# A change to a kernel

A Trainium2 kernel in Tile. Each change is traced through the code before it is run; then its result is given, and at the end why.

## The inputs

The reference program's inputs, by name, type and shape:

~~~text
L0_attn_x: float32 [4, 2048, 512]
L0_attn_ln_g: float32 [512]
L0_attn_ln_b: float32 [512]
L0_attn_W_qkv: float32 [512, 1536]
L0_attn_b_qkv: float32 [1536]
L0_attn_W_gate: float32 [512, 512]
L0_attn_b_gate: float32 [512]
L0_attn_W_proj: float32 [512, 512]
L0_attn_b_proj: float32 [512]
L0_ffn_U1: float32 [512, 128]
L0_ffn_V1: float32 [128, 2048]
L0_ffn_b1: float32 [2048]
L0_ffn_U2: float32 [2048, 128]
L0_ffn_V2: float32 [128, 512]
L0_ffn_b2: float32 [512]
~~~

## The kernel

This version passes the check below.

~~~python
from contextlib import ExitStack
import concourse.bass as bass
import concourse.tile as tile
from concourse import mybir
from concourse._compat import with_exitstack
from concourse.masks import make_identity, make_upper_triangular
F32 = mybir.dt.float32
I32 = mybir.dt.int32
AF = mybir.ActivationFunctionType
ALU = mybir.AluOpType
AX = mybir.AxisListType
P = 128
EPS = 1e-5
@with_exitstack
def tile_linear_attention_block(
    ctx: ExitStack,
    tc: tile.TileContext,
    x: bass.AP,
    ln_g: bass.AP,
    ln_b: bass.AP,
    w_qkv: bass.AP,
    b_qkv: bass.AP,
    w_gate: bass.AP,
    b_gate: bass.AP,
    w_proj: bass.AP,
    b_proj: bass.AP,
    u1: bass.AP,
    v1: bass.AP,
    b1: bass.AP,
    u2: bass.AP,
    v2: bass.AP,
    b2: bass.AP,
    out: bass.AP,
):
    nc = tc.nc
    B, T, D = x.shape
    DH = 32
    H = D // DH
    NK = D // P
    HG = P // DH
    FF = v1.shape[1]
    NF = FF // P
    R = u1.shape[1]
    NJ = 4
    NP = 2
    BT = NP * P
    NC = B * T // P
    SEQ = T // P
    assert D == 512 and R == P and T % (NJ * P) == 0
    xf = x.flatten_outer_dims()
    of = out.flatten_outer_dims()
    const = ctx.enter_context(tc.tile_pool(name="const", bufs=1))
    xp = ctx.enter_context(tc.tile_pool(name="xp", bufs=12))
    work = ctx.enter_context(tc.tile_pool(name="work", bufs=1))
    psum = ctx.enter_context(tc.tile_pool(name="psum", bufs=1, space=bass.MemoryType.PSUM))
    dram = ctx.enter_context(tc.tile_pool(name="dram", bufs=1, space=bass.MemoryType.DRAM))
    def bank(name):
        return psum.tile([P, 512], F32, tag="bank", bufs=6, name=name)
    x_of = {}
    def load_x(c):
        t = xp.tile([P, D], F32, tag="x", name=f"x_{c}")
        nc.sync.dma_start(t, xf[bass.ts(c, P), :])
        x_of[c] = t
    def columns(src, n, name, queue):
        t = const.tile([P, n], F32, tag=name, name=name)
        queue.dma_start(t, src.rearrange("(k p) -> p k", p=P))
        return t
    def weights(src, name):
        k, n = src.shape[0] // P, src.shape[1]
        t = const.tile([P, k, n], F32, tag=name, name=name)
        step = max(1, k // 4)
        pieces = []
        for c in range(0, k, step):
            pieces.append(
                lambda c=c: nc.sync.dma_start(
                    t[:, c : c + step, :],
                    src[c * P : (c + step) * P, :].rearrange("(k p) n -> p k n", p=P),
                )
            )
        return t, pieces
    def load(pieces):
        for piece in pieces:
            piece()
    def row(src, tag, bufs, name, queue):
        t = work.tile([1, D], F32, tag=tag, bufs=bufs, name=name)
        queue.dma_start(t, src.unsqueeze(0))
        return t
    load_x(0)
    bg_one = row(b_gate, "a", 4, "bg_one", nc.scalar)
    bp_one = row(b_proj, "oT", 1, "bp_one", nc.scalar)
    b2_one = row(b2, "back", 1, "b2_one", nc.scalar)
    b_col = columns(ln_b, NK, "b_col", nc.scalar)
    g_col = columns(ln_g, NK, "g_col", nc.scalar)
    B11, B21, B22, T4, T1, T2, T3 = range(7)
    B12 = T3
    NH = NK // 2
    wgv = const.tile([P, 7, NH, D], F32, tag="wgv", name="wgv")
    wqk = const.tile([P, 7, NH, D], F32, tag="wqk", name="wqk")
    def load_half(t, slot, src, half, col):
        for k in range(NH):
            at = (half * NH + k) * P
            nc.sync.dma_start(t[:, slot, k, :], src[at : at + P, col : col + D])
    load_half(wgv, B11, w_gate, 0, 0)
    load_half(wgv, B21, w_gate, 1, 0)
    for c in range(1, NJ):
        load_x(c)
    load_half(wgv, B12, w_qkv, 0, 2 * D)
    load_half(wgv, B22, w_qkv, 1, 2 * D)
    load_half(wqk, B11, w_qkv, 0, 0)
    load_half(wqk, B21, w_qkv, 1, 0)
    bqkv_one = [row(b_qkv[bass.ts(n, D)], "a", 4, f"bqkv_one_{n}", nc.sync) for n in range(3)]
    load_half(wqk, B12, w_qkv, 0, D)
    load_half(wqk, B22, w_qkv, 1, D)
    for c in range(NJ, 2 * NJ):
        load_x(c)
    wp, pieces = weights(w_proj, "wp")
    load(pieces)
    b1_col = columns(b1, NF, "b1_col", nc.sync)
    u1_sb, pieces = weights(u1, "u1_sb")
    load(pieces)
    v1_sb, pieces = weights(v1, "v1_sb")
    load(pieces)
    u2_sb, pieces = weights(u2, "u2_sb")
    load(pieces)
    v2_sb, pieces = weights(v2, "v2_sb")
    load(pieces)
    def rows(t, slots):
        return [t[:, slot, k, :] for slot in slots for k in range(NH)]
    rows_of = [rows(wqk, (B11, B21)), rows(wqk, (B12, B22)), rows(wgv, (B12, B22))]
    rows_gate = rows(wgv, (B11, B21))
    ident = const.tile([P, P], F32, tag="ident", name="ident")
    make_identity(nc, ident)
    causal = const.tile([P, P], F32, tag="causal", name="causal")
    make_upper_triangular(nc, causal, val=1.0, diag=True)
    keep = const.tile([P, NK, P + 1], F32, tag="keep", name="keep")
    nc.gpsimd.memset(keep, 1.0)
    nc.gpsimd.memset(keep[:, :, 0:1], 0.0)
    eps_col = const.tile([P, 1], F32, tag="eps_col", name="eps_col")
    nc.gpsimd.memset(eps_col, EPS)
    first_root = const.tile([P, 1], F32, tag="first_root", name="first_root")
    nc.scalar.activation(first_root, eps_col, AF.Sqrt)
    def new_moments(name):
        return work.tile([P, NJ, nc.vector.BN_AGGR_DIM], F32, tag="mv", bufs=5, name=name)
    def moments(src, mv, j):
        st = work.tile([P, nc.vector.BN_STATS_DIM], F32, tag="st", bufs=3, name="st")
        nc.vector.bn_stats(st, src)
        nc.vector.bn_aggr(mv[:, j, :], st)
    def inverse_root(v, tag, name):
        n = v.shape[-1]
        sd = work.tile([P, 2 * NJ], F32, tag="sd", bufs=2, name=f"sd_{name}")[:, 0:n]
        nc.scalar.activation(sd, v, AF.Sqrt)
        rs = work.tile([P, 2 * NJ], F32, tag=tag, bufs=5, name=f"{tag}_{name}")[:, 0:n]
        nc.vector.reciprocal(rs, sd)
        return rs
    def inverse_root_by_steps(v, tag, name):
        n = v.shape[-1]
        rs = work.tile([P, 2 * NJ], F32, tag=tag, bufs=5, name=f"{tag}_{name}")[:, 0:n]
        nc.gpsimd.tensor_scalar(
            rs.bitcast(I32), v.bitcast(I32), -0.5, float(0x5F3759DF), ALU.mult, ALU.add
        )
        t = work.tile([P, 2 * NJ], F32, tag="newton_t", name=f"newton_t_{name}")[:, 0:n]
        for _ in range(3):
            nc.gpsimd.tensor_mul(t, rs, rs)
            nc.gpsimd.tensor_mul(t, t, v)
            nc.gpsimd.tensor_scalar(t, t, -0.5, 1.5, ALU.mult, ALU.add)
            nc.gpsimd.tensor_mul(rs, rs, t)
        return rs
    def variances(n, name):
        return work.tile([P, 2 * NJ], F32, tag="newton_v", bufs=2, name=f"v_{name}")[:, 0:n]
    def normalizer(mean, rs, name, engine):
        n = rs.shape[-1]
        shift = work.tile([P, NJ], F32, tag="shift", bufs=6, name=f"shift_{name}")[:, 0:n]
        engine.tensor_mul(shift, mean, rs)
        engine.tensor_scalar_mul(shift, shift, -1.0)
        return rs, shift
    def normalized(src, norm, j, name):
        t = work.tile([P, D], F32, tag="xn", bufs=2, name=name)
        rs, shift = norm
        nc.scalar.activation(
            t, src, AF.Identity, scale=rs[:, j : j + 1], bias=shift[:, j : j + 1]
        )
        return t
    def features_first(src, name):
        ps = bank(name)
        for k in range(NK):
            nc.tensor.transpose(ps[:, bass.ts(k, P)], src[:, bass.ts(k, P)], ident)
        return ps.rearrange("p (g t) -> p g t", t=P)
    NQ = P // DH
    def blocks(src, name):
        st = work.tile([P, NQ, NK, DH], F32, tag="blocks", bufs=3, name=f"blocks_{name}")
        nc.vector.transpose(
            st.rearrange("p j k t -> p k j t"), src.rearrange("p (k j m) -> p k j m", k=NK, m=DH)
        )
        return st
    back = []
    def transfers_back():
        while back:
            back.pop(0)()
    def turned_in_quarters(src, to, name):
        st = blocks(src, name)
        dr = dram.tile([P, NQ, P], F32, tag="dr", bufs=6, name=f"dr_{name}")
        nc.sync.dma_start(dr, st.rearrange("p j k t -> p j (k t)"))
        transfers_back()
        def read():
            for i in range(NQ):
                nc.sync.dma_start(
                    to[:, i].rearrange("p k t -> p (k t)"),
                    dr[i * DH : (i + 1) * DH].rearrange("m j f -> j m f"),
                )
        back.append(read)
    features = []
    def features_back():
        while features:
            features.pop(0)()
    def turned(src, new_tile, name):
        st = blocks(src, name)
        dr = dram.tile([DH, NQ, NK, NQ, DH], F32, tag="drn", bufs=2, name=f"drn_{name}")
        for i in range(NQ):
            nc.sync.dma_start(
                dr[:, :, :, i, :].rearrange("m j k t -> m (j k) t"),
                st[i * DH : (i + 1) * DH].rearrange("m j k t -> m (j k) t"),
            )
        features.append(
            lambda: nc.sync.dma_start(
                new_tile().rearrange("p k t -> p (k t)"),
                dr.rearrange("m j k i t -> j m (k i t)"),
            )
        )
    first_norm = {}
    def first_norm_factors(chunks, mv):
        n = len(chunks)
        at = slice(chunks[0] % NJ, chunks[-1] % NJ + 1)
        name = str(chunks[0])
        inverse, engine = inverse_root_by_steps, nc.gpsimd
        if chunks[0] < 2 * NJ:
            inverse, engine = inverse_root, nc.vector
        v = variances(2 * n, name)
        engine.tensor_scalar_add(v[:, 0:n], mv[:, at, 1], EPS)
        engine.tensor_scalar(v[:, n:], mv[:, at, 1], 1.0 + EPS, EPS * EPS, ALU.mult, ALU.add)
        rs = inverse(v, "rs_o", name)
        norm = normalizer(mv[:, at, 0], rs[:, n:], f"o{name}", engine)
        back = work.tile([P, NJ], F32, tag="unscale", bufs=2, name=f"unscale_{name}")[:, 0:n]
        engine.tensor_mul(back, rs[:, 0:n], rs[:, n:])
        engine.tensor_mul(back, back, v[:, n:])
        for n, c in enumerate(chunks):
            first_norm[c] = norm, n, back[:, n : n + 1]
    xlT_of = {}
    def normalize_chunk(c):
        norm, n, _ = first_norm[c]
        xl = normalized(x_of[c], norm, n, f"xl_{c}")
        def new_tile():
            if c not in xlT_of:
                xlT_of[c] = work.tile([P, NK, P], F32, tag="xlT", bufs=2, name=f"xlT_{c}")
            return xlT_of[c]
        if c >= NJ:
            return lambda: turned(xl, new_tile, f"xl_{c}")
        return lambda: nc.scalar.copy(new_tile(), features_first(xl, f"ps_xl_{c}"))
    def project(c, w, name):
        ps = bank(name)
        for k in range(NK):
            nc.tensor.matmul(
                ps, xlT_of[c][:, k, :], w[k], start=(k == 0), stop=(k == NK - 1)
            )
        return ps
    def temp(name):
        return work.tile([P, D], F32, tag="tmp", bufs=5, name=name)
    def gate_of(c):
        ps = project(c, rows_gate, f"ps_g_{c}")
        gate = new_gate(c)
        gate_input(c, gate, ps)
        return gate
    def new_gate(c):
        return work.tile([P, D], F32, tag="gate", bufs=2, name=f"gate_{c}")
    def gate_input(c, gate, product):
        nc.vector.scalar_tensor_tensor(gate, product, first_norm[c][2], bg_row, ALU.mult, ALU.add)
    def sigmoid_of(c, gate):
        total = work.tile([P, 1], F32, tag="total", bufs=NJ, name=f"total_{c}")
        nc.scalar.activation(gate, gate, AF.Sigmoid, accum_out=total)
        rg = work.tile([P, 1], F32, tag="rg", bufs=NJ, name=f"rg_{c}")
        return total, rg
    def gate_factor(total, rg):
        nc.vector.tensor_scalar(rg, total, 1.0 / D, EPS, ALU.mult, ALU.add)
        nc.vector.reciprocal(rg, rg)
    def combinations(c):
        a, b = xlT_of[c], xlT_of[c + 1]
        s = work.tile([P, 4, NH, P], F32, tag="combos", name=f"combos_{c}")
        lo, hi = slice(0, NH), slice(NH, NK)
        nc.gpsimd.tensor_add(s[:, 0], b[:, lo], b[:, hi])
        nc.gpsimd.tensor_sub(s[:, 1], s[:, 0], a[:, lo])
        nc.gpsimd.tensor_sub(s[:, 2], a[:, lo], b[:, lo])
        nc.gpsimd.tensor_sub(s[:, 3], a[:, hi], s[:, 1])
        return s
    def half_product(ps, stationary, w, slot, more=False):
        for k in range(NH):
            nc.tensor.matmul(
                ps,
                stationary[:, k, :],
                w[:, slot, k, :],
                start=(k == 0 and not more),
                stop=(k == NH - 1),
                skip_group_check=True,
            )
    def gates_and_values(c, s, meanwhile):
        a, b = xlT_of[c], xlT_of[c + 1]
        lo, hi = slice(0, NH), slice(NH, NK)
        ps1 = bank(f"ps_g_{c}")
        half_product(ps1, a[:, lo], wgv, B11)
        t1 = temp(f"g1_{c}")
        nc.scalar.copy(t1, ps1)
        ps2 = bank(f"ps_gu_{c}")
        half_product(ps2, s[:, 1], wgv, T2)
        u2 = temp(f"gu2_{c}")
        nc.vector.tensor_add(u2, ps2, t1)
        ps5 = bank(f"ps_g_{c + 1}")
        half_product(ps5, s[:, 2], wgv, T3)
        u3 = temp(f"gu3_{c}")
        nc.vector.tensor_add(u3, ps5, u2)
        meanwhile()
        half_product(ps1, a[:, hi], wgv, B21, more=True)
        g0 = new_gate(c)
        gate_input(c, g0, ps1)
        done = [sigmoid_of(c, g0)]
        half_product(ps5, b[:, hi], wgv, T4, more=True)
        g1 = new_gate(c + 1)
        nc.vector.tensor_add(g1, ps5, u2)
        gate_input(c + 1, g1, g1)
        done.append(sigmoid_of(c + 1, g1))
        loaded = work.tile([P, 1], F32, tag="loaded", name=f"loaded_{c}")
        nc.scalar.activation(loaded, eps_col, AF.Gelu_apprx_tanh)
        ps3 = bank(f"ps_gt_{c}")
        half_product(ps3, s[:, 0], wgv, T1)
        t5 = temp(f"g5_{c}")
        nc.vector.tensor_add(t5, ps3, bqkv_row[:, 2 * D : 3 * D])
        v0 = new_values(c)
        nc.gpsimd.tensor_add(v0, u2, t5)
        ps4 = bank(f"ps_v_{c}")
        half_product(ps4, s[:, 3], wgv, B22)
        v1 = new_values(c + 1)
        nc.gpsimd.tensor_add(v1, u3, t5)
        nc.vector.tensor_add(v0, ps4, v0)
        for n, g in enumerate((g0, g1)):
            gate_factor(*done[n])
            gates[c + n] = g, done[n][1]
        values[c], values[c + 1] = v0, v1
    def queries_and_keys(c, s, meanwhile):
        a, b = xlT_of[c], xlT_of[c + 1]
        bq, bkq = bqkv_row[:, 0:D], bqkv_row[:, D : 2 * D]
        def half(ps, stationary, slot, more=False):
            half_product(ps, stationary, wqk, slot, more)
        def square(c, n, t):
            gate, rg = gates[c]
            nc.vector.scalar_tensor_tensor(t, t, 0.0, gate, ALU.max, ALU.mult)
            if n == 0:
                nc.scalar.activation(t, t, AF.Square, scale=rg)
                nc.scalar.activation(t, t, AF.Identity, bias=eps_col)
                return t
            sq = work.tile([P, D], F32, tag="k", bufs=3, name=f"k_{c}")
            nc.scalar.activation(sq, t, AF.Square, scale=rg)
            return sq
        ps1 = bank(f"ps_q_{c}")
        half(ps1, a[:, 0:NH], B11)
        t1 = temp(f"t1_{c}")
        nc.vector.tensor_add(t1, ps1, bq)
        ps2 = bank(f"ps_u2_{c}")
        half(ps2, s[:, 1], T2)
        u2 = temp(f"u2_{c}")
        nc.vector.tensor_add(u2, ps2, t1)
        half(ps1, a[:, NH:NK], B21, more=True)
        nc.vector.tensor_add(t1, ps1, bq)
        q0 = square(c, 0, t1)
        ps3 = bank(f"ps_t5_{c}")
        half(ps3, s[:, 0], T1)
        t5 = temp(f"t5_{c}")
        nc.vector.tensor_add(t5, ps3, bkq)
        u4 = temp(f"u4_{c}")
        nc.gpsimd.tensor_add(u4, u2, t5)
        qT0 = turn_queries(c, q0)
        ps5 = bank(f"ps_q_{c + 1}")
        half(ps5, s[:, 2], T3)
        u3 = temp(f"u3_{c}")
        nc.vector.tensor_add(u3, ps5, u2)
        meanwhile()
        ps4 = bank(f"ps_k_{c}")
        half(ps4, s[:, 3], B22)
        nc.vector.tensor_add(u4, ps4, u4)
        k0 = square(c, 1, u4)
        nc.gpsimd.tensor_add(u3, u3, t5)
        half(ps5, b[:, NH:NK], T4, more=True)
        kq0 = turn_keys(c, k0)
        nc.vector.tensor_add(u2, ps5, u2)
        q1 = square(c + 1, 0, u2)
        k1 = square(c + 1, 1, u3)
        transfers_back()
        def second():
            qT1 = turn_queries(c + 1, q1)
            kq1 = turn_keys(c + 1, k1)
            pairs[c + 1] = k1, qT1, kq1
        pairs[c] = k0, qT0, kq0
        return second
    def values_of(c):
        ps = project(c, rows_of[2], f"ps_v_{c}")
        values[c] = v = new_values(c)
        nc.vector.tensor_add(v, ps, bqkv_row[:, 2 * D : 3 * D])
    def new_values(c):
        return work.tile([P, D], F32, tag="v", bufs=3, name=f"v_{c}")
    state = {"S": None, "sums": None, "bank": None}
    def turn_queries(c, q):
        qT = work.tile([P, NQ, NK, DH], F32, tag="qT", bufs=3, name=f"qT_{c}")
        turned_in_quarters(q, qT, f"q_{c}")
        return qT
    def turn_keys(c, k):
        t = work.tile([P, NQ, NK, DH], F32, tag="kq", bufs=2, name=f"kq_{c}")
        turned_in_quarters(k, t, f"k_{c}")
        nc.gpsimd.tensor_scalar_add(k, k, EPS)
        return t
    def new_keys(c):
        kT = work.tile([P, NK, P + 1], F32, tag="kT", bufs=2, name=f"kT_{c}")
        if c % SEQ == 0:
            nc.gpsimd.memset(kT[:, :, 0:1], 0.0)
        else:
            nc.gpsimd.tensor_copy(kT[:, :, 0:1], state["sums"][:, :, P : P + 1])
        return kT
    def keys_of(kT, kq):
        nc.scalar.activation(
            kT[:, :, 1 : P + 1].rearrange("p k (i t) -> p k i t", t=DH),
            kq.rearrange("p i k t -> p k i t"),
            AF.Identity,
            bias=eps_col,
        )
    def sums_of(c, kT, qT):
        sums = work.tile([P, NK, P + 1], F32, tag="sums", name=f"sums_{c}")
        flat = "p g t -> p (g t)"
        nc.vector.tensor_tensor_scan(
            sums.rearrange(flat),
            keep.rearrange(flat),
            kT.rearrange(flat),
            0.0,
            ALU.mult,
            ALU.add,
        )
        state["sums"] = sums
        qs = work.tile([P, NK, P], F32, tag="qsum", name=f"qsum_{c}")
        nc.gpsimd.tensor_mul(
            qs.rearrange("p k (i t) -> p k i t", t=DH),
            qT.rearrange("p i k t -> p k i t"),
            sums[:, :, 1 : P + 1].rearrange("p k (i t) -> p k i t", t=DH),
        )
        return qs
    def scores_of(c, qT, kT):
        ps = [bank(f"ps_a_{c}_{r}") for r in range(HG)]
        for g in range(NK):
            for r in range(HG):
                rows = slice(r * DH, (r + 1) * DH)
                nc.tensor.matmul(
                    ps[r][:, bass.ts(g, P)],
                    kT[rows, g, 1 : P + 1],
                    qT[rows, :, g, :],
                    start=True,
                    stop=True,
                )
        scores = []
        for r in range(HG):
            a = work.tile([P, NK, P], F32, tag="a", bufs=4, name=f"a_{c}_{r}")
            nc.vector.tensor_tensor(
                a,
                ps[r].rearrange("p (g t) -> p g t", t=P),
                causal.unsqueeze(1).to_broadcast([P, NK, P]),
                ALU.mult,
            )
            scores.append(a)
        return scores
    def inverse_denominators(c, qs):
        back = work.tile([P, NK, P], F32, tag="back", name=f"back_{c}")
        nc.vector.transpose(back.rearrange("p g t -> p (g t)"), qs.rearrange("p g t -> p (g t)"))
        den = work.tile([P, H], F32, tag="den", bufs=2, name=f"den_{c}")
        nc.vector.reduce_sum(den, back.rearrange("p g (r d) -> p (g r) d", d=DH), axis=AX.X)
        nc.vector.tensor_scalar_add(den, den, EPS)
        nc.vector.reciprocal(den, den)
        inv = work.tile([P, NK, P], F32, tag="back", name=f"inv_{c}")
        nc.vector.transpose(
            inv.rearrange("p g t -> p (g t)"), den.unsqueeze(2).to_broadcast([P, H, DH])
        )
        return inv
    def weighted(c, scores, qT, k, v, inv):
        S = state["S"]
        first = c % SEQ == 0
        num = bank(f"ps_n_{c}")
        if not first:
            for g in range(NK):
                for r in range(HG):
                    rows = slice(r * DH, (r + 1) * DH)
                    nc.tensor.matmul(
                        num[rows, bass.ts(g, P)],
                        S[rows, g, :],
                        qT[rows, :, g, :],
                        start=(g == 0),
                        stop=False,
                        skip_group_check=True,
                    )
        for g in range(NK):
            for r in range(HG):
                h = g * HG + r
                nc.tensor.matmul(
                    num[r * DH : (r + 1) * DH, bass.ts(g, P)],
                    v[:, h * DH : (h + 1) * DH],
                    scores[r][:, g, :],
                    start=first and g == 0,
                    stop=True,
                    skip_group_check=True,
                )
        oT = work.tile([P, NK, P], F32, tag="oT", name=f"oT_{c}")
        nc.vector.tensor_tensor(oT, num.rearrange("p (g t) -> p g t", t=P), inv, ALU.mult)
        if c % SEQ != SEQ - 1:
            if first:
                state["bank"] = psum.tile([P, 512], F32, tag="S", name=f"ps_S_{c}")
            for g in range(NK):
                for r in range(HG):
                    h = slice((g * HG + r) * DH, (g * HG + r + 1) * DH)
                    nc.tensor.matmul(
                        state["bank"][r * DH : (r + 1) * DH, bass.ts(g, DH)],
                        k[:, h],
                        v[:, h],
                        start=first and g == 0,
                        stop=True,
                        skip_group_check=True,
                    )
            new = work.tile([P, NK, DH], F32, tag="S", bufs=2, name=f"S_{c}")
            nc.vector.tensor_copy(
                new, state["bank"][:, 0 : NK * DH].rearrange("p (g e) -> p g e", e=DH)
            )
            state["S"] = new
        return oT
    def project_out(c, oT, mv):
        ps = bank(f"ps_p_{c}")
        for g in range(NK):
            nc.tensor.matmul(ps, oT[:, g, :], wp[:, g, :], start=(g == 0), stop=(g == NK - 1))
        xt = x_of[c]
        nc.vector.tensor_add(xt, ps, xt)
        moments(xt, mv, c % NJ)
    x2T_of = {}
    def second_norm(chunks, mv):
        at = slice(chunks[0] % NJ, chunks[-1] % NJ + 1)
        name = str(chunks[0])
        v = variances(len(chunks), f"f{name}")
        nc.gpsimd.tensor_scalar_add(v, mv[:, at, 1], EPS)
        rs = inverse_root_by_steps(v, "rs_f", name)
        norm = normalizer(mv[:, at, 0], rs, f"f{name}", nc.gpsimd)
        def normalize(n, c):
            b, j = divmod(c, NP)
            if b not in x2T_of:
                x2T_of[b] = work.tile([P, NP, NQ, NK, DH], F32, tag="x2T", name=f"x2T_{b}")
            xt = x_of[c]
            x2 = normalized(xt, norm, n, f"x2_{c}")
            nc.gpsimd.tensor_add(xt, xt, b2_row)
            to = x2T_of[b][:, j]
            if c < NC - 1:
                turned_in_quarters(x2, to, f"x2_{c}")
                return None
            return lambda: nc.scalar.copy(
                to.rearrange("p i k t -> p k i t"),
                features_first(x2, f"ps_x2_{c}").rearrange("p k (i t) -> p k i t", t=DH),
            )
        return [lambda n=n, c=c: normalize(n, c) for n, c in enumerate(chunks)]
    def feed_forward(b):
        x2T = x2T_of.pop(b)
        held = {"h": {}}
        def down():
            ps = bank(f"ps_P_{b}")[:, 0:BT]
            for k in range(NK):
                nc.tensor.matmul(
                    ps,
                    u1_sb[:, k, :],
                    x2T[:, :, :, k, :].rearrange("p j i t -> p (j i) t"),
                    start=(k == 0),
                    stop=(k == NK - 1),
                )
            if b < NC // NP - 1:
                held["p"] = work.tile([P, BT], F32, tag="pT", name=f"pT_{b}")
            else:
                held["p"] = temp(f"pT_{b}")[:, 0:BT]
            nc.vector.tensor_copy(held["p"], ps)
        def hidden(f):
            ps = bank(f"ps_h_{b}_{f}")[:, 0:BT]
            nc.tensor.matmul(ps, v1_sb[:, 0, bass.ts(f, P)], held["p"], start=True, stop=True)
            h = work.tile([P, BT], F32, tag="h", bufs=3, name=f"h_{b}_{f}")
            nc.scalar.activation(h, ps, AF.Gelu_apprx_tanh, bias=b1_col[:, f : f + 1])
            held["h"][f] = h
        def gather(f):
            nc.tensor.matmul(
                held["q"], u2_sb[:, f, :], held["h"].pop(f), start=(f == 0), stop=(f == NF - 1)
            )
        def both(f):
            if f < NF:
                hidden(f)
            if f == 2:
                held["q"] = psum.tile([P, 512], F32, tag="acc", name=f"ps_Q_{b}")[:, 0:BT]
            if f >= 2:
                gather(f - 2)
            if f == NF + 1:
                held["qs"] = work.tile([P, BT], F32, tag="pT", name=f"qs_{b}")
                nc.vector.tensor_copy(held["qs"], held["q"])
        def up(j):
            c = b * NP + j
            ps = bank(f"ps_u_{c}")
            nc.tensor.matmul(ps, held["qs"][:, bass.ts(j, P)], v2_sb[:, 0, :], start=True, stop=True)
            xt = x_of.pop(c)
            nc.vector.tensor_add(xt, ps, xt)
            nc.sync.dma_start(of[bass.ts(c, P), :], xt)
        return (
            [down]
            + [lambda f=f: both(f) for f in range(NF + 2)]
            + [lambda j=j: up(j) for j in range(NP)]
        )
    rest = []
    def pump(n):
        for _ in range(min(n, len(rest))):
            rest.pop(0)()
    ones = keep[:, 0, 1 : P + 1]
    bg_row = const.tile([P, D], F32, tag="bg_row", name="bg_row")
    bqkv_row = const.tile([P, 3 * D], F32, tag="bqkv_row", name="bqkv_row")
    bp_row = const.tile([P, D], F32, tag="bp_row", name="bp_row")
    b2_row = const.tile([P, D], F32, tag="b2_row", name="b2_row")
    def spread(to, one, name):
        ps = bank(name)
        nc.tensor.matmul(ps, ones[0:1, :], one, start=True, stop=True)
        return lambda: nc.scalar.copy(to, ps)
    offsets = {}
    def offset_terms(n):
        t = offsets[n] = temp(f"offset_{n}")
        nc.vector.tensor_scalar_mul(t, rows_of[n][0], b_col[:, 0:1])
        for k in range(1, NK):
            nc.vector.scalar_tensor_tensor(
                t, rows_of[n][k], b_col[:, k : k + 1], t, ALU.mult, ALU.add
            )
        nc.vector.tensor_add(t[0:1, :], t[0:1, :], bqkv_one[n])
    def gain_in_weights(n, engine):
        for k in range(NK):
            w, gain = rows_of[n][k], g_col[:, k : k + 1]
            if engine is nc.scalar:
                engine.activation(w, w, AF.Copy, scale=gain)
            else:
                engine.tensor_scalar_mul(w, w, gain)
    def offset_sum(n):
        cols = slice(n * D, (n + 1) * D)
        ps = bank(f"ps_b_{n}")
        nc.tensor.matmul(ps, ones, offsets.pop(n), start=True, stop=True)
        if n == 1:
            nc.vector.tensor_sub(bqkv_row[:, cols], ps, bqkv_row[:, 0:D])
        else:
            nc.scalar.copy(bqkv_row[:, cols], ps)
    ctx.enter_context(tc.manual_schedule())
    mv_first = mv_second = None
    gates, values = {}, {}
    pairs = {}
    keys = {}
    combos = {}
    waiting = []
    def combine(c):
        combos[c] = combinations(c)
    def first_moments(n):
        nonlocal mv_first
        if n >= NC:
            return
        if n % NJ == 0:
            mv_first = new_moments(f"mv_{n // NJ}")
        moments(x_of[n], mv_first, n % NJ)
        if n % NJ == NJ - 1:
            first_norm_factors(range(n + 1 - NJ, n + 1), mv_first)
    def new_keys_in_step(c):
        kT = new_keys(c)
        keys_of(kT, pairs[c][2])
        keys[c] = kT, None
    def sums_and_products(c):
        if c not in keys:
            new_keys_in_step(c)
        kT = keys[c][0]
        keys[c] = kT, sums_of(c, kT, pairs[c][1])
    def scores_in_step(e):
        return scores_of(e, pairs[e][1], keys[e][0])
    def denominators_in_step(e):
        nc.gpsimd.tensor_add(x_of[e], x_of[e], bp_row)
        return inverse_denominators(e, keys[e][1])
    def rest_of_attention(e, scores, inv):
        return weighted(e, scores, pairs[e][1], pairs[e][0], values.pop(e), inv)
    def project_in_step(e, oT):
        nonlocal mv_second
        if e % NJ == 0:
            mv_second = new_moments(f"mv2_{e // NJ}")
        project_out(e, oT, mv_second)
    def nothing():
        pass
    def normalize_pair(c):
        if c < NC:
            return [normalize_chunk(n) for n in (c, c + 1)]
        return []
    def difference(w, to, engine):
        one, other = {T1: (B12, B11), T2: (B22, T1), T3: (B22, B12), T4: (B21, T2)}[to]
        engine.tensor_sub(w[:, to], w[:, one], w[:, other])
    early = work.tile([P, NP, NQ, NK, DH], F32, tag="x2T", name="xlT_early")
    for j in range(NP):
        xlT_of[2 + j] = early[:, j].rearrange("p i k t -> p (i k t)").rearrange(
            "p (k t) -> p k t", t=P
        )
    def sigmoids(chunks, inputs):
        done = [sigmoid_of(c, gate) for c, gate in zip(chunks, inputs)]
        for c, gate, (total, rg) in zip(chunks, inputs, done):
            gate_factor(total, rg)
            gates[c] = gate, rg
    mv = new_moments("mv_0")
    moments(x_of[0], mv, 0)
    first_norm_factors([0], mv)
    spread(bg_row, bg_one, "ps_bg")()
    spread(bp_row, bp_one, "ps_bp")()
    b2_spread = spread(b2_row, b2_one, "ps_b2")
    normalize_chunk(0)()
    for c in range(1, NJ):
        moments(x_of[c], mv, c)
    first_norm_factors(range(1, NJ), mv)
    turn_xl = normalize_chunk(1)
    offset_terms(2)
    g0 = gate_of(0)
    turn_xl()
    offset_terms(0)
    turn_xl = [normalize_chunk(c) for c in (2, 3)]
    g1 = gate_of(1)
    b2_spread()
    gain_in_weights(2, nc.scalar)
    for turn in turn_xl:
        turn()
    offset_sum(2)
    gain_in_weights(0, nc.scalar)
    combine(0)
    offset_terms(1)
    gain_in_weights(1, nc.vector)
    difference(wqk, T1, nc.vector)
    difference(wqk, T2, nc.vector)
    values_of(0)
    offset_sum(0)
    values_of(1)
    difference(wqk, T3, nc.gpsimd)
    difference(wqk, T4, nc.gpsimd)
    offset_sum(1)
    sigmoids((0, 1), (g0, g1))
    def moments_meanwhile():
        first_moments(NJ)
        first_moments(NJ + 1)
    second = queries_and_keys(0, combos.pop(0), moments_meanwhile)
    combine(2)
    second()
    transfers_back()
    g2 = gate_of(2)
    first_moments(NJ + 2)
    first_moments(NJ + 3)
    turn_xl = normalize_pair(NJ)
    g3 = gate_of(3)
    sums_and_products(0)
    sigmoids((2, 3), (g2, g3))
    values_of(2)
    scores = scores_in_step(0)
    new_keys_in_step(1)
    for n in (8, 9):
        load_x(n)
    held = {}
    def denominators_meanwhile():
        held["inv"] = denominators_in_step(0)
    second = queries_and_keys(2, combos.pop(2), denominators_meanwhile)
    oT = rest_of_attention(0, scores, held["inv"])
    sums_and_products(1)
    for turn in turn_xl:
        turn()
    scores = scores_in_step(1)
    features_back()
    inv = denominators_in_step(1)
    new_keys_in_step(2)
    values_of(3)
    for to in (T1, T2, T4, T3):
        difference(wgv, to, nc.gpsimd)
    project_in_step(0, oT)
    oT = rest_of_attention(1, scores, inv)
    sums_and_products(2)
    scores = scores_in_step(2)
    second()
    transfers_back()
    project_in_step(1, oT)
    combine(NJ)
    inv = denominators_in_step(2)
    waiting += second_norm([0, 1], mv_second)
    oT = rest_of_attention(2, scores, inv)
    for n in (8, 9):
        first_moments(n)
    for c in range(NJ, NC, 2):
        e = c - 1
        for n in (c + 6, c + 7):
            if n < NC:
                load_x(n)
        held = {}
        def denominators():
            held["inv"] = denominators_in_step(e)
        later = c == NJ
        gates_and_values(c, combos[c], nothing if later else denominators)
        if later:
            sums_and_products(e)
            while waiting:
                waiting.pop(0)()
            transfers_back()
            project_in_step(2, oT)
            turn_xl = normalize_pair(c + 2)
        scores = scores_in_step(e)
        second = queries_and_keys(c, combos.pop(c), denominators if later else nothing)
        rest += feed_forward((c - 4) // NP)
        pump(1)
        oT = rest_of_attention(e, scores, held["inv"])
        features_back()
        second()
        for n in (c + 6, c + 7):
            first_moments(n)
        pump(4)
        project_in_step(e, oT)
        transfers_back()
        if later:
            for turn in turn_xl:
                turn()
            features_back()
        sums_and_products(c)
        waiting += second_norm([e - 1, e], mv_second)
        pump(4)
        scores = scores_in_step(c)
        inv = denominators_in_step(c)
        pump(4)
        while waiting:
            waiting.pop(0)()
        transfers_back()
        oT = rest_of_attention(c, scores, inv)
        if c + 2 < NC:
            combine(c + 2)
        pump(6)
        project_in_step(c, oT)
        pump(len(rest))
        sums_and_products(c + 1)
        for turn in normalize_pair(c + 4):
            turn()
    e = NC - 1
    waiting += second_norm([e - 1], mv_second)
    rest += feed_forward(NC // NP - 2)
    pump(1)
    scores = scores_in_step(e)
    inv = denominators_in_step(e)
    pump(3)
    waiting.pop(0)()
    transfers_back()
    oT = rest_of_attention(e, scores, inv)
    pump(2)
    project_in_step(e, oT)
    norm = second_norm([e], mv_second)
    pump(7)
    turn = norm[0]()
    pump(5)
    turn()
    pump(len(rest) - NP)
    last = feed_forward(NC // NP - 1)
    last.pop(0)()
    pump(len(rest))
    rest += last
    pump(len(rest))
_INS = [
    "L0_attn_x",
    "L0_attn_ln_g",
    "L0_attn_ln_b",
    "L0_attn_W_qkv",
    "L0_attn_b_qkv",
    "L0_attn_W_gate",
    "L0_attn_b_gate",
    "L0_attn_W_proj",
    "L0_attn_b_proj",
    "L0_ffn_U1",
    "L0_ffn_V1",
    "L0_ffn_b1",
    "L0_ffn_U2",
    "L0_ffn_V2",
    "L0_ffn_b2",
]
_OUTS = [((4, 2048, 512), "float32")]
def kernel(**inputs):
    import numpy as _np
    import concourse.bacc as _bacc
    import concourse.tile as _tile
    from concourse import mybir as _mybir
    from concourse.bass_utils import run_bass_kernel_spmd as _run
    nc = _bacc.Bacc("TRN2", target_bir_lowering=False, num_devices=1)
    arrays, args = {}, []
    for name in _INS:
        a = _np.ascontiguousarray(inputs[name])
        arrays[f"in_{name}_dram"] = a
        args.append(
            nc.dram_tensor(
                f"in_{name}_dram", a.shape, _mybir.dt.from_np(a.dtype), kind="ExternalInput"
            ).ap()
        )
    for i, (shape, dtype) in enumerate(_OUTS):
        dt = _mybir.dt.from_np(_np.dtype(dtype))
        args.append(nc.dram_tensor(f"out_{i}_dram", shape, dt, kind="ExternalOutput").ap())
    with _tile.TileContext(nc) as tc:
        tile_linear_attention_block(tc, *args)
    r = _run(nc, [arrays], core_ids=[0])
    got = tuple(r.results[0][f"out_{i}_dram"] for i in range(len(_OUTS)))
    return got[0]
~~~

## The check

Each version is built for the chip and then run in the instruction-level simulator with its race detector on. The run must end, and the outputs must be finite and agree with the reference within bounds. A version can fail by a data race, a semaphore race, a deadlock, NaN or inf, wrong values, a read of memory that it has not written, or a refusal by the build. The simulator fills memory that was never written with NaN and refuses most reads of bytes that still belong to an earlier tile. Tile gives a tile its slot at its first write; tiles of one tag take their slots in the order in which the code first writes them, while other ready work may be reordered; a deadlock over slots is found when the kernel is built. The race detector takes semaphore waits and drains, with what follows from them, as order. Queue order serves between TensorE's matmuls and transposes, except in the row-tile case below; on another engine it does not order a compute instruction's write after an earlier compute instruction's read, whatever the distance. It also counts as data races, when nothing orders them, two engines on one PSUM bank and 32-partition quadrant, reads included; two matmuls from different row tiles of one tiling mode into one bank and quadrant; and two Pool instructions in which different Q7 cores both read or both write the same 16 partitions, the cores being counted from each operand's start partition. A wait on an engine's compute instruction covers its earlier compute instructions. Most reads of SBUF or PSUM bytes last written under another tensor's name are refused, padding included.

## Change 1, to the kernel above

~~~diff
--- before.py
+++ after.py
@@ -485,12 +485,15 @@
         S = state["S"]
         first = c % SEQ == 0
         num = bank(f"ps_n_{c}")
+        def place(g, r):
+            at = r ^ (g % 2 * 2)
+            return num[at * DH : (at + 1) * DH, bass.ts(g, P)]
         if not first:
             for g in range(NK):
                 for r in range(HG):
                     rows = slice(r * DH, (r + 1) * DH)
                     nc.tensor.matmul(
-                        num[rows, bass.ts(g, P)],
+                        place(g, r),
                         S[rows, g, :],
                         qT[rows, :, g, :],
                         start=(g == 0),
@@ -501,7 +504,7 @@
             for r in range(HG):
                 h = g * HG + r
                 nc.tensor.matmul(
-                    num[r * DH : (r + 1) * DH, bass.ts(g, P)],
+                    place(g, r),
                     v[:, h * DH : (h + 1) * DH],
                     scores[r][:, g, :],
                     start=first and g == 0,
@@ -509,7 +512,19 @@
                     skip_group_check=True,
                 )
         oT = work.tile([P, NK, P], F32, tag="oT", name=f"oT_{c}")
-        nc.vector.tensor_tensor(oT, num.rearrange("p (g t) -> p g t", t=P), inv, ALU.mult)
+        by_parity = "p (g two t) -> p g two t"
+        ps = num.rearrange(by_parity, two=2, t=P)
+        for odd, to, at in (
+            (0, slice(0, P), slice(0, P)),
+            (1, slice(0, P // 2), slice(P // 2, P)),
+            (1, slice(P // 2, P), slice(0, P // 2)),
+        ):
+            nc.vector.tensor_tensor(
+                oT.rearrange("p (g two) t -> p g two t", two=2)[to, :, odd],
+                ps[at, :, odd],
+                inv.rearrange("p (g two) t -> p g two t", two=2)[to, :, odd],
+                ALU.mult,
+            )
         if c % SEQ != SEQ - 1:
             if first:
                 state["bank"] = psum.tile([P, 512], F32, tag="S", name=f"ps_S_{c}")
~~~

### Trace

1. The diff, in order.
 - Hunk 1 adds `place(g, r)` in `weighted`: `at = r ^ (g % 2 * 2)`, which returns `num[at*32:(at+1)*32, g*128:(g+1)*128]`. The state matmuls (`S[rows, g, :]` with `qT[rows, :, g, :]`) write there instead of to `num[rows, ...]`. It touches one PSUM slot of tag `bank`.
 - Hunk 2: the value matmuls (`v` with `scores[r]`) write to the same `place(g, r)`.
 - Hunk 3: the single VectorE multiply into `oT` becomes three. One covers even g on all partitions. Two cover odd g, with the partition halves exchanged between `ps` and `oT`/`inv`.
 - No tag, buffer count, semaphore call or DMA changes.

2. Index map of `place`. For g = 0 and 2, `at` for r = 0,1,2,3 is 0,1,2,3. For g = 1 and 3 it is 2,3,0,1. The map is one to one for each g, so every (quadrant, 128-column block) of `num` belongs to exactly one head. The last trip, g = 3, r = 3, gives `num[32:64, 384:512]`, within [128, 512]. The two loops call the same function, so both contributions of a head meet in one place. That part agrees.

3. Do the three multiplies restore the layout? `num.rearrange("p (g two t) -> p g two t", two=2, t=P)` gives [128, 2, 2, 128]. `ps[at, :, 1]` picks blocks 1 and 3. `oT` and `inv` split as NK = 2 × 2, and `[to, :, 1]` also picks g = 1 and 3. With `to` 0:64 and `at` 64:128, oT partitions 0..31 (head r = 0) read partitions 64..95, which is quadrant 2 = 0 ^ 2. Partitions 32..63 (r = 1) read quadrant 3. The third tuple sends r = 2,3 to quadrants 0,1. Shapes are [128,2,128] for the even call and [64,2,128] for the odd ones. The values come out right.

4. Are these operands legal for VectorE? One tensor input is in PSUM (`ps`) and one in SBUF (`inv`), so the limit of one PSUM tensor input holds. There are never two SBUF tensor inputs, so the different-quadrant hang condition does not apply. Each operand starts at partition 0 or 64, the dtype is fp32 and the partition counts match. The writes cover 128×2×128 plus two times 64×2×128 elements, which is all of `oT`, so `project_out` reads no unwritten byte. This place closes.

5. Written bits of `num`. At c = 0, `first` is true and the state loop is skipped. The value matmuls at g = 0 carry `start=True` into quadrants 0..3, each clearing its own quadrant of the bank. For g = 1, r = 0 the target is quadrant 2, columns 128..255. Quadrant 2 was cleared by g = 0, r = 2, issued two instructions earlier, so the write overwrites. For c = 1, SEQ = 2048/128 = 16 makes `first` false. The state matmuls at g = 0 have `start=True`, those at g = 1..3 find clear bits and overwrite, and the value matmuls with `start=False` accumulate. Taken in issue order, the arithmetic is right.

6. Array tiles of the value matmuls. `v[:, h*32:(h+1)*32]` has K = 128 and M = 32: all rows of the array, with the column tile given by the output's start partition. Every one has the same full row extent, so two of them in one quadrant are not from different row tiles. Exchanging quadrants changes only the column tile. For c = 0 nothing is wrong.

7. Array tiles of the state matmuls, first run at c = 1. `S[rows, g, :]` and `qT[rows, :, g, :]` start at partition 32r with K = 32, so the row tile is r. The output starts at partition 32·at, so the column tile is `at`. A position with unequal row and column is legal: the Trainium skill's TensorE page takes the row from the operands' start partition and the column from the output's. Is the pairing still exclusive? Before the change, row tile r wrote only quadrant r for all g. After it:
 - g = 0: row tiles 0,1,2,3 write quadrants 0,1,2,3.
 - g = 1: row tiles 0,1,2,3 write quadrants 2,3,0,1.
 - g = 2: as g = 0; g = 3: as g = 1.
 Quadrant 2 of the bank is therefore written by row tile 2 (g = 0, columns 0..127) and then by row tile 0 (g = 1, columns 128..255), two instructions later. Quadrant 0 is written by row tile 0, then by row tile 2 at g = 1. All 16 matmuls target one 2 KiB bank in the 32-row, 32-column mode.

8. Do the disjoint columns rescue it? The Trainium skill's PSUM page states that two TensorE writes from different row tiles of one tiling mode into one bank and quadrant raise the collision error, measured at 4 or more fp32 columns per matmul. Here each matmul writes 128 columns. The check counts the pair by bank and quadrant, so columns do not matter.

9. Does anything order the pair? The state loop has no instruction of another engine between g = 0 and g = 1; the body is only `nc.tensor.matmul`. Operands `S` and `qT` were ready before the loop, and a wait on VectorE or a DMA for them does not wait on the preceding matmul. Tile leaves two TensorE instructions to queue order, and the check accepts queue order except across row tiles. No drain or wait on TensorE's own completion is printed in the loop. The question stays open in the bad direction: the pair (g = 0, r = 2) and (g = 1, r = 0) is unordered.

10. Do neighbouring places hide a similar pair or a protection? `scores_of` also uses 32-row tiles, but sends row tile r to its own bank `ps[r]`, so each bank sees one row tile. The `state["bank"]` matmuls have K = 128. The state loop against the following value loop is a change of tiling mode, not two row tiles of one mode. None of these adds a wait inside the state loop.

11. The new VectorE reads against TensorE. All three multiplies read the `num` bank after the value matmuls, and Tile's bank tracking makes them wait on TensorE. The slot's release depends on all accessors, including the two added ones. The `oT` write to disjoint halves precedes `project_out`, which waits for the last VectorE instruction and with it the earlier ones. No fault there.

12. Weighing. Layout, written bits, legality and the split multiply all hold, so wrong values, NaN and a build refusal have no support. The remaining fault is the quadrant exchange in the state loop: two row tiles into one bank and quadrant, with nothing between them, on every non-first chunk from c = 1, independent of scheduling. The forecast is a data race reported on the `num` bank at the state matmuls.

Verdict before the run: it fails with a data race (chance of passing: 4 in 100).

### Result

The version failed with a data race.

~~~text
PsumBankConflict: PSUM bank conflict (core 0): PE WRITE(ps_n_1_719) and the earlier PE WRITE(ps_n_1_719) both use PSUM bank 1, partitions 64-95, and nothing orders them: the earlier instruction is PE instruction #153 and engine PE is only synchronized with PE instructions through #139. PSUM collision: two Tensor Engine matmuls from different row tiles (stationary operands at SBUF partitions 64 and 0, tiling mode 32x32) write the same PSUM bank quadrant (partitions 64-95 and 64-95) without ordering. The PE array runs different row tiles of one tiling mode concurrently; on trn2 this is NRT error 1004 (PSUM_COLLISION) at 4 or more fp32 columns per matmul and silently wrong sums at 1-2 columns.
Prior Instruction I-722 :  PE Matmult out=[dt.float32@ps_n_1_719_set+32768:[[512, 32], [1, 128]]] in=[dt.float32@qT_1_408_set+32768:[[512, 32], [128, 4], [1, 32]], dt.float32@S_0_634_set+8192:[[128, 32], [1, 32]]] start_tensor_calc=True stop_tensor_calc=False tile_size=(32, 32) tile_position=(64, 64) 
Current Instruction I-724 :  PE Matmult out=[dt.float32@ps_n_1_719_set+32896:[[512, 32], [1, 128]]] in=[dt.float32@qT_1_408_set+32:[[512, 32], [128, 4], [1, 32]], dt.float32@S_0_634_set+32:[[128, 32], [1, 32]]] start_tensor_calc=False stop_tensor_calc=False tile_size=(32, 32) tile_position=(0, 64) 
~~~

## Trying a fix

Step 7 found it: I-722 (g = 0, r = 2, tile position 64,64) and I-724 (g = 1, r = 0, position 0,64) meet in `ps_n_1`, bank 1, partitions 64-95. Separate banks for even and odd g give each quadrant one row tile and keep the exchange.

~~~diff
--- before.py
+++ after.py
@@ -485,8 +485,8 @@
         S = state["S"]
         first = c % SEQ == 0
-        num = bank(f"ps_n_{c}")
+        num = [bank(f"ps_n_{c}_{odd}") for odd in range(2)]
         def place(g, r):
             at = r ^ (g % 2 * 2)
-            return num[at * DH : (at + 1) * DH, bass.ts(g, P)]
+            return num[g % 2][at * DH : (at + 1) * DH, bass.ts(g, P)]
         if not first:
             for g in range(NK):
@@ -497,5 +497,5 @@
                         S[rows, g, :],
                         qT[rows, :, g, :],
-                        start=(g == 0),
+                        start=(g < 2),
                         stop=False,
                         skip_group_check=True,
@@ -508,5 +508,5 @@
                     v[:, h * DH : (h + 1) * DH],
                     scores[r][:, g, :],
-                    start=first and g == 0,
+                    start=first and g < 2,
                     stop=True,
                     skip_group_check=True,
@@ -514,5 +514,5 @@
         oT = work.tile([P, NK, P], F32, tag="oT", name=f"oT_{c}")
         by_parity = "p (g two t) -> p g two t"
-        ps = num.rearrange(by_parity, two=2, t=P)
+        ps = [n.rearrange(by_parity, two=2, t=P) for n in num]
         for odd, to, at in (
             (0, slice(0, P), slice(0, P)),
@@ -522,5 +522,5 @@
             nc.vector.tensor_tensor(
                 oT.rearrange("p (g two) t -> p g two t", two=2)[to, :, odd],
-                ps[at, :, odd],
+                ps[odd][at, :, odd],
                 inv.rearrange("p (g two) t -> p g two t", two=2)[to, :, odd],
                 ALU.mult,
~~~

The even bank pairs row tile r with quadrant r, the odd bank with r ^ 2. `start` at g = 0 and g = 1 clears all four quadrants of each bank, and only written blocks are read. One more of six `bank` slots is used; PSUM stays at eight banks. Earlier `bank` tiles have their last reads before `weighted`, so a slot deadlock is unlikely. A fault hidden in the split multiplies is the remaining risk. Chance of passing: 90 in 100.

The patched version passed the check.

The run confirms that two banks for `num` clear the reported pair and that the three multiplies read right values; no chip ran it. The patch cures the fault by placement: each bank and quadrant has one row tile in the state loop. It gives up a second `bank` slot per chunk, with two of four column blocks unused in each. The `start` lines were not tested alone. `scores_of` already separates its row tiles.

## Why change 1 failed

The rule is in the check and on the Trainium skill's PSUM page: unordered writes from different row tiles of one tiling mode must not share a bank and quadrant. In the passing kernel `num[rows, bass.ts(g, P)]` protected the bank, since row tile r wrote only quadrant r. A chip can meet the fault too: 128 columns exceed the 4 from which the message names error 1004.

The trace in hindsight. The forecast was right. Step 7 decided it by listing row tiles against quadrants for g = 0 to 3. Step 8 rightly set disjoint columns aside, and step 9 found only TensorE work between the pair. The run bears out step 9's view that nothing orders it. The patched version passes with the multiplies that steps 3 and 4 judged right still split in three.

To carry over. When a change moves the operand partitions, the output partitions or the bank of matmuls that use row tiles, list for each PSUM bank and quadrant which row tiles of each tiling mode write it. More than one row tile of one mode there without an ordering counts as a collision, even on disjoint columns.
